# A change to a kernel

A Trainium2 kernel in raw Bass. Each change is traced through the code before it is run; then its result is given, and at the end why.

## The inputs

From the reference program:

~~~python
kernel_name = 'mk_flamingo_gated_d1_seqx_r4_0c01fd'
~~~

The reference program's inputs, by name, type and shape:

~~~text
x: float32 [16, 128, 256]
ctx_1024: float32 [16, 128, 256]
g_xattn: float32 [1]
g_ffn: float32 [1]
L0_xattn_igate_w: float32 [8, 768]
L0_xattn_igate_b: float32 [8]
L0_xattn_fgate_w: float32 [8, 768]
L0_xattn_fgate_b: float32 [8]
L0_xattn_norm_w: float32 [256]
L0_ffn_rw1: float32 [256, 1024]
L0_ffn_rb1: float32 [1024]
L0_ffn_rw2: float32 [1024, 8]
L0_ffn_rb2: float32 [8]
L0_ffn_ew1: float32 [8, 256, 1024]
L0_ffn_eb1: float32 [8, 1024]
L0_ffn_ew2: float32 [8, 1024, 256]
L0_ffn_eb2: float32 [8, 256]
~~~

## The kernel

This version passes the check below. Parts that the changes do not touch are left out, as marked.

~~~python
from contextlib import ExitStack
import numpy as np
import concourse.bass as bass
from concourse import mybir
ALU = mybir.AluOpType
ACT = mybir.ActivationFunctionType
AXX = mybir.AxisListType.X
F32 = mybir.dt.float32
F32R = mybir.dt.float32r
BF16 = mybir.dt.bfloat16
I32 = mybir.dt.int32
U32 = mybir.dt.uint32
P = 128
NB, S, C = 16, 128, 256
NH, DH = 8, 32
N = NB * S
H = 1024
NE, TOPK, CAP = 8, 2, 1024
KC = C // P
KH = H // P
PAIRS = NB // 2
TILES = (N * TOPK + NE * (P - 1)) // P
SLOTS = NE * CAP
EMPTY_ROW = SLOTS
# ... lines 25 to 31 stand in the diff
DEN_MAX = 1.0e18
GW = 32
NG = P // GW
class Count:
    def __init__(self, sem):
        self.sem, self.n = sem, 0
    def inc(self, ins):
        ins.then_inc(self.sem, 1)
        self.n += 1
# ... lines 41 to 51 left out
def has(p):
    return 0 <= p < PAIRS
def reached(eng, sem, value):
    if isinstance(value, int) and value <= 0:
        return
# ... lines 57 to 63 stand in the diff
    def dram(name, shape, dt):
        return nc.dram_tensor(name, shape, dt, kind="Internal").ap()
    m_dram = dram("m_dram", (NB, NH * S), F32)
    xf_tab = dram("xf_tab", (N + P, C), F32)
    meta_tab = dram("meta_tab", (SLOTS + P, 2), I32)
    with ExitStack() as stack:
        def sb(name, shape, dt=F32):
            return stack.enter_context(nc.sbuf_tensor(name, shape, dt))
        def sem(name):
            return stack.enter_context(nc.semaphore(name))
        ps = stack.enter_context(nc.psum_tensor("ps", [P, 8, 512], F32))
        cst_sb = sb("cst_sb", [P, 464])
# ... lines 76 to 84 stand in the diff
        far_i = sb("far_i", [P, P], BF16)
        tok_sb = sb("tok_sb", [P, NB], I32)
# ... lines 87 to 89 left out
        norm_sb = sb("norm_sb", [P, C])
        normg = sb("normg", [P, C])
        g2 = sb("g2", [P, 2])
        tg = sb("tg", [P, 2])
# ... lines 94 to 100 stand in the diff
        def part_at(name, shape, at, dt=F32):
            return nc.alloc_sbuf_tensor_at(name, shape, dt, offset=arena_at + at)
        W_BYTES = 4 * WS * KC * H
        LAST = 4 * (WS - 1) * KC * H
        w1h = part_at("w1h", [P, WS, KC, H], 0, F32R)
        w1l = part_at("w1l", [P, WS, KC, H], W_BYTES, F32R)
        w2h = part_at("w2h", [P, WS, KH, C], 2 * W_BYTES, F32R)
# ... lines 108 to 154 left out
        mask = sb("mask", [P, 2, NE], BF16)
        before = sb("before", [P, 2, NE], BF16)
        pm = sb("pm", [P, 2, 2, NE])
        pos = sb("pos", [P, 2, 2])
        over = sb("over", [P, 2, 2])
        slot = sb("slot", [P, 2, 2])
# ... lines 161 to 189 stand in the diff
        xTh = sb("xTh", [P, KC, P], F32R)
        xTl = sb("xTl", [P, KC, P], F32R)
        hTh = sb("hTh", [P, KH, P], F32R)
        hTl = sb("hTl", [P, KH, P], F32R)
        S4 = ps[:, 0:4, 0:256]
        O2 = ps[:, 4, 0:NH * (DH + 1)].rearrange("p (g n) -> p g n", g=2)
        O4 = O2.rearrange("p g (j d) -> p g j d", j=4)
        LGT = ps[:, 7, 0:2 * P]
# ... lines 198 to 203 stand in the diff
        M0 = (ps[:, 5:7, :], ps[:, bass.ds(4, 2, 3), :])
        GTS = ps[:, 6, 0:NB * 16].rearrange("p (b n) -> p b n", b=NB)
        FC = ps[:, 2, 2 * P:3 * P]
# ... lines 207 to 219 left out
        HP = ps[:, 0:2, :]
        HT = ps[:, 2:4, :].rearrange("p b (m t) -> p (b m) t", m=4)
        YP = ps[:, 4, 0:C]
        XT = ps[:, 5, 0:KC * P].rearrange("p (c t) -> p c t", c=KC)
# ... lines 224 to 228 left out
        raw_in = [sem(f"raw_in{part}") for part in range(2)]
        b2_in = sem("b2_in")
        rw1h_ready = sem("rw1h_ready")
        rw1l_ready = sem("rw1l_ready")
        w1h_ready = sem("w1h_ready")
        w1l_ready = sem("w1l_ready")
        w2h_ready = sem("w2h_ready")
        w2l_ready = sem("w2l_ready")
# ... lines 237 to 280 left out
        rows_out = sem("rows_out")
# ... lines 282 to 292 left out
        pfx_done = sem("pfx_done")
# ... lines 294 to 300 stand in the diff
        var_r, rstd_r = sem("var_r"), sem("rstd_r")
        dve_step = sem("dve_step")
        act_step = sem("act_step")
        metag_in = [sem(f"metag_in{u}") for u in range(UB)]
        metas_in = [sem(f"metas_in{u}") for u in range(UB)]
        gathered = [sem(f"gathered{u}") for u in range(UB)]
# ... lines 307 to 321 left out
        def consts(eng):
            eng.wait_ge(cst_in, 16 * N_CST)
# ... lines 324 to 340 stand in the diff
            return w[:, bass.ds(place, 1), :, :].rearrange("p a k n -> p (a k n)")
# ... lines 342 to 350 left out
        def _(sp):
# ... lines 352 to 363 left out
            sp.dma_start(tri[:], tri_in).then_inc(tri_in_s, 16)
            sp.dma_start(norm_sb[:], norm_w.partition_broadcast(P)).then_inc(norm_in, 16)
            sp.dma_start(g2[:, 0:1], g_x.partition_broadcast(P)).then_inc(norm_in, 16)
            sp.dma_start(g2[:, 1:2], g_f.partition_broadcast(P)).then_inc(norm_in, 16)
# ... lines 368 to 374 stand in the diff
            sp.dma_start(meta_tab, meta_init).then_inc(tables_init, 16)
            sp.wait_ge(setup_pool, 2)
            sp.dma_start(xf_tab[N:N + P, :], zeros[:]).then_inc(tables_init, 16)
            sp.dma_start(out[N:N + P, :], zeros[:]).then_inc(tables_init, 16)
# ... lines 379 to 386 left out
            def body(j):
                p = j - 2
                if j and has(j + 1):
                    sp.wait_ge(d_ready, 2 * j + 1)
                    load_m(j + 1, 0)
                if has(p):
                    sp.wait_ge(xf_ready, p + 1)
                    sp.dma_start(out[p * 2 * P:(p + 1) * 2 * P, :].rearrange("(b p) c -> p b c", p=P),
                                 xr[:]).then_inc(rows_out, 16)
                    sp.dma_start(xf_tab[p * 2 * P:(p + 1) * 2 * P, :].rearrange("(b p) c -> p b c", p=P),
                                 xf[:, p % 2, :, :]).then_inc(rows_out, 16)
# ... lines 398 to 414 stand in the diff
                return row, lambda: sp.dma_start(dst[:, u, :], meta_tab[bass.ds(row, P), :]).then_inc(s, 16)
            def for_gather(i, u, j):
                _, load = load_meta(i, u, meta_g, metag_in[u])
                reached(sp, gathered[u], 16 * j)
                load()
            def for_scatter(i, u, j):
                _, load = load_meta(i, u, meta_s, metas_in[u])
# ... lines 422 to 458 stand in the diff
            sp.wait_ge(rows_out, 32 * PAIRS)
        @block.tensor
        def _(pe):
            def transposes_T(g, *chunks):
                for c in chunks:
# ... lines 464 to 469 left out
                    for u in range(GB):
                        src = xn[:, g % 2, u, :] if c < 2 else pairs[:, 2 * g + u // 2, 2 + u % 2, :]
                        ins = pe.transpose(ps[:, c, u * P:(u + 1) * P], src[:, c % 2 * P:(c % 2 + 1) * P], ident[:])
# ... lines 473 to 526 left out
            def router_hidden(p, m):
# ... lines 528 to 534 left out
                for n, (w, t, k) in enumerate(terms):
                    ins = pe.matmul(RH(m), w[:, k, m * P:(m + 1) * P], t[:, k, :],
                                    start=(n == 0), stop=(n == len(terms) - 1))
                ins.then_inc(rh_done, 1)
            def router_logits(p):
                pe.wait_ge(rh_ready, KH * (p + 1))
                reached(pe, pfx_read, p)
                for half_of in range(2):
                    for n in range(NG):
                        m = NG * half_of + n
                        ins = pe.matmul(LGT[GW * n:GW * (n + 1), :], rw2_sb[:, m, :], hbuf[:, m, :],
                                        start=(half_of == 0), stop=(half_of == 1), tile_position=(0, GW * n))
                ins.then_inc(lgT_done, 1)
            def logits_back(p):
                pe.wait_ge(lgT_ready, p + 1)
                for b in range(2):
                    ins = pe.matmul(LG[:, b, :], lgT[:, b, :], fold[:, 0:NE], start=True, stop=True)
# ... lines 552 to 557 stand in the diff
                ins.then_inc(pfx_done, 1)
            def body(j):
# ... lines 560 to 639 left out
            pe.wait_ge(d_ready, 1)
# ... lines 641 to 652 stand in the diff
                for c in range(KC):
                    ins = pe.transpose(XT[:, c, :], xg[:, u, c * P:(c + 1) * P], ident[:])
# ... lines 655 to 661 stand in the diff
                    for q, (t, w, k) in enumerate(terms):
                        ins = pe.matmul(HP[:, n, :], t[:, k, :],
                                        w[:, bass.ds(place_of(code), 1), k, n * 512:(n + 1) * 512].rearrange("p a n -> p (a n)"),
                                        start=(q == 0), stop=(q == len(terms) - 1))
                ins.then_inc(l1_done, 1)
            def h_transpose(i):
                pe.wait_ge(h_act, i + 1)
                reached(pe, hpre_ready, 2 * i)
                for m in range(KH):
# ... lines 671 to 677 stand in the diff
                        pe.wait_ge(hTl_ready, 2 * i + m // 4 + 1)
                    for t, w in ((hTh, w2h), (hTh, w2l), (hTl, w2h)):
                        first, last = m == 0 and (t, w) == (hTh, w2h), m == KH - 1 and t is hTl
                        ins = pe.matmul(YP, t[:, m, :],
# ... lines 682 to 706 stand in the diff
            chain = Count(dve_step)
            def link(ins):
                chain.inc(ins)
                chain.wait(ve)
# ... lines 711 to 768 left out
            def rest_of_xfT(p):
                ve.wait_ge(xfT_ready, p + 1)
                ve.tensor_tensor(xfTl, ps[:, 5:7, 256:512],
                                 xfTh.bitcast(F32), ALU.subtract).then_inc(xfTl_ready, 1)
            def rest_of_rw1():
                late_consts(ve)
# ... lines 775 to 780 stand in the diff
                                 split_weights(w1h, place).bitcast(F32), ALU.subtract).then_inc(w1l_ready, 1)
            def rest_of_w2(e, place):
                ve.wait_ge(w2h_ready, e + 1)
                ve.tensor_tensor(split_weights(w2l, place), raw_weights(e % 2, 1),
                                 split_weights(w2h, place).bitcast(F32), ALU.subtract).then_inc(w2l_ready, 1)
# ... lines 786 to 830 left out
            def mark(p):
# ... lines 832 to 835 left out
                ve.tensor_tensor(before[:, 1, :], before[:, 0, :], mask[:, 0, :], ALU.add).then_inc(mask_ready, 1)
            def shares(p):
                ve.wait_ge(ee_ready, p + 1)
                link(ve.tensor_scalar(s1[:], ee[:], 1.0, None, ALU.add))
# ... lines 840 to 845 stand in the diff
                ve.wait_ge(pfx_read, p + 1)
                link(ve.tensor_reduce(pos[:], pm[:], AXX, ALU.add))
                link(ve.tensor_scalar(over[:], pos[:], float(CAP), float(4 * SLOTS), ALU.is_ge, ALU.mult))
# ... lines 849 to 856 left out
            def body(j):
# ... lines 858 to 867 left out
                if has(j - 1):
                    square_sums(j - 1)
                    denominators(j - 1)
# ... lines 871 to 876 stand in the diff
                    rest_of_xfT(j - 2)
# ... lines 878 to 887 left out
                if has(j - 1):
# ... lines 889 to 897 stand in the diff
            consts(ve)
            for c in range(2):
                link(ve.tensor_copy(w_gc[:, c, 0:16], w_gate[:, c, :]))
            ve.tensor_tensor(w_gc[:, 2:4, 0:16], w_gate[:, 2:4, :], w_gate[:, 4:6, :], ALU.add).then_inc(setup_dve, 1)
# ... lines 902 to 909 left out
            ve.tensor_scalar(far_i[:], ident, FAR, None, ALU.mult).then_inc(far_ready, 1)
            copy_gates(2)
            copy_gates(3)
            chain.restart(ve)
            gate_curves()
# ... lines 915 to 950 stand in the diff
                                 xTh[:].rearrange("p k t -> p (k t)").bitcast(F32), ALU.subtract).then_inc(xTl_ready, 1)
            def bias_h(i, e):
                for q in range(2):
                    if q == 0:
                        ve.wait_ge(ht_done, i + 1)
                    ms = slice(4 * q, 4 * q + 4)
                    ve.tensor_tensor(hpre[:, ms, :], HT[:, ms, :],
                                     b1[:, bass.ds(e, 1), ms].rearrange("p a m -> p (a m)").unsqueeze(2)
                                     .broadcast_to([P, 4, P]), ALU.add).then_inc(hpre_ready, 1)
            def rest_of_h(i):
                for q in range(2):
                    ve.wait_ge(hT_ready, 2 * i + q + 1)
                    ms = slice(4 * q, 4 * q + 4)
                    ve.scalar_tensor_tensor(hTl[:, ms, :], hpre[:, ms, :], 0.0, hTh[:, ms, :].bitcast(F32),
                                            ALU.max, ALU.subtract).then_inc(hTl_ready, 1)
            def bias_y(i, e):
                ve.wait_ge(l2_done, i + 1)
# ... lines 968 to 1000 stand in the diff
                for c in chunks:
                    act.wait_ge(t_done, copied(g, c))
                    act.activation(qk_chunk(g, c), ps[:, c, :].rearrange("p (a u t) -> p a u t", a=2, u=2),
                                   ACT.Copy).then_inc(qkT_ready, 1)
            def copy_v(p):
                act.wait_ge(vc_done, p + 1)
                for u in range(2):
                    ins = act.activation(v_of(2 * p + u)[:, :, 0:DH],
# ... lines 1009 to 1047 left out
            def split_rw1():
                late_consts(act)
                act.activation(rw1h.rearrange("p k h -> p (k h)"), hbuf[:].rearrange("p m t -> p (m t)"),
                               ACT.Copy).then_inc(rw1h_ready, 1)
            def split_off(part, e, place):
# ... lines 1053 to 1058 stand in the diff
            def body(j):
                def relus(p, *chunks):
# ... lines 1061 to 1068 left out
                relus(j - 3, 4, 5)
                if has(j - 1):
# ... lines 1071 to 1078 stand in the diff
                    decay(j, 1)
                relus(j - 2, 0)
                if has(j - 3):
                    gate_exp(j - 3)
                relus(j - 2, 1)
                if has(j):
# ... lines 1085 to 1094 stand in the diff
            copy_v(0)
            copy_T(2, 2, 3)
# ... lines 1097 to 1117 left out
            act.wait_ge(setup_pool, SETUP)
# ... lines 1119 to 1126 stand in the diff
                act.activation(xTh[:].rearrange("p k t -> p (k t)"), ps[:, 5, 0:KC * P], ACT.Copy).then_inc(xT_ready, 1)
            def copy_h(i):
                act.wait_ge(l1_done, i + 1)
                reached(act, ht_done, i)
                act.activation(h_sb, HP.rearrange("p b n -> p (b n)"), ACT.Copy).then_inc(h_act, 1)
            def relu_h(i):
                for q in range(2):
                    act.wait_ge(hpre_ready, 2 * i + q + 1)
                    if q == 0:
                        reached(act, l2_done, i)
                    ms = slice(4 * q, 4 * q + 4)
                    act.activation(hTh[:, ms, :], hpre[:, ms, :], ACT.Relu).then_inc(hT_ready, 1)
            def gate_y(i, u, j):
                act.wait_ge(yb_ready, i + 1)
# ... lines 1141 to 1166 stand in the diff
            pool.memset(zeros[:], 0.0).then_inc(setup_pool, 1)
            pool.memset(w_gc[:], 0.0).then_inc(setup_pool, 1)
            pool.memset(rw2_sb[:], 0.0).then_inc(setup_pool, 1)
            pool.memset(rb2_sb[:], 0.0).then_inc(setup_pool, 1)
# ... lines 1171 to 1175 left out
            def causal(p, u):
                pool_waits(pool, step, (m_bc_in[u], 16 * p))
                pool.affine_select(out=m_bc[:, u, :].rearrange("p (h s) -> p h s", h=NH),
                                   in_=m_bc[:, u, :].rearrange("p (h s) -> p h s", h=NH),
                                   pattern=[[0, NH], [1, S]], compare_op=ALU.is_ge, fill=FAR,
                                   base=0, channel_multiplier=-1).then_inc(masked, 1)
# ... lines 1182 to 1187 left out
            def body(j):
                if j and has(j):
                    causal(j, 1)
                if has(j - 1):
                    power(rs[:], vh[:], 16, var_h, rstd_h, j)
                if has(j + 1):
                    causal(j + 1, 0)
                if has(j - 4):
                    send_slots(j - 4)
                if has(j - 1):
                    power(rstd[:, 0, 0:2], vare[:, 0, 0:2], 2, var_r, rstd_r, j)
# ... lines 1199 to 1203 left out
                    pool.memset(v_part[g][:, :, :, DH], 1.0).then_inc(setup_pool, 1)
# ... lines 1205 to 1215 stand in the diff
                                        bass.IndirectOffsetOnAxis(meta_g[:, u, 0:1].bitcast(U32), 0),
                                        bounds_check=N + P - 1, oob_is_err=True).then_inc(gathered[u], 16)
# ... lines 1218 to 1223 left out
            def tile_body(j, first, left):
                for u in range(UB):
                    i = UB * j + u
                    if left is None or u + AHEAD < left:
                        gather(i + AHEAD, (u + AHEAD) % UB, j + (u + AHEAD) // UB)
# ... lines 1229 to 1235 stand in the diff
            with pool.Fori(1, TILES // UB - 2) as j:
                tile_body(j, False, None)
            tile_body(TILES // UB - 2, False, 2 * UB)
# ... lines 1239 to 1243 left out
def kernel(**inputs):
# ... lines 1245 to 1256 left out
    cst = _np.zeros((P, 464), _np.float32)
    cst[:, 0:P] = _np.eye(P)
    cst[:, P:2 * P] = -_np.triu(_np.ones((P, P)))
    cst[:, 256:264] = _np.arange(NE)
# ... lines 1261 to 1267 stand in the diff
    tri = _np.ones((P, 2, P), _np.float32)
    tri[:, 0, :] = _np.triu(_np.ones((P, P)), 1)
    a["tri"] = tri.astype(ml_dtypes.bfloat16)
# ... lines 1271 to 1284 left out
~~~

## The check

Each version is built for the chip and then run in the instruction-level simulator with its race detector on. The run must end, and the outputs must be finite and agree with the reference within bounds. A version can fail by a data race, a semaphore race, a deadlock, NaN or inf, wrong values, a read of memory that it has not written, or a refusal by the build. The simulator fills memory that was never written with NaN and refuses most reads of bytes that still belong to an earlier tile.

## Change 1, to the kernel above

~~~diff
--- before.py
+++ after.py
@@ -25,7 +25,11 @@
 UB = 3
 WS = 3
 AHEAD = 4
+NX = NE + 1
+EP = 6
+EARLY = EP * 2 * P * TOPK // NE // P
 assert TILES % UB == 0 and NB % 4 == 0 and PAIRS == NE
+assert EARLY == UB and (N * TOPK - EARLY * P + NE * (P - 1)) // P <= TILES - EARLY
 EPS_LN, EPS_DEN = 1e-5, 1e-6
 SCALE = float(DH) ** -0.5
 FAR = 1.0e30
@@ -57,7 +61,6 @@
     eng.wait_ge(sem, value)
 LAG = 4
 BODIES = PAIRS + LAG
-IDLE_MM = 56
 GB = 4
 def build(nc, x, ctx_in, g_x, g_f, wg, gb, norm_w, rw1, rb1t, rw2, rb2, ew1, eb1t, ew2, eb2,
           cst, tri_in, tokids, meta_init, out):
@@ -76,9 +79,11 @@
         ident = cst_sb[:, 0:P]
         triu_neg = cst_sb[:, P:2 * P]
         iota_e = cst_sb[:, 256:256 + NE]
-        blk_thr = cst_sb[0:1, 264:272]
-        exp_row = cst_sb[0:1, 272:280]
-        tile_id = cst_sb[0:1, 280:280 + TILES]
+        blk_thr = cst_sb[:, 264:272]
+        exp_row = cst_sb[:, 272:280]
+        tile_of = cst_sb[:, 280:281]
+        row_of_tile = cst_sb[:, 281:282]
+        follows = cst_sb[:, 282:282 + NX]
         fold = cst_sb[:, 320:336]
         cmat = cst_sb[:, 336:464]
         tri = sb("tri", [P, 2, P], BF16)
@@ -94,7 +99,7 @@
         rb1_sb = sb("rb1_sb", [P, KH])
         rw2_sb = sb("rw2_sb", [P, KH, GW])
         rb2_sb = sb("rb2_sb", [P, 1])
-        b1 = sb("b1", [P, NE, KH])
+        b1 = sb("b1", [P, NX, KH])
         pairs = sb("pairs", [P, PAIRS, 8, C])
         arena_at = (nc.sbuf_base + 31) // 32 * 32
         sb("arena", [P, 4 * WS * KC * H])
@@ -161,29 +166,31 @@
         slot_i = sb("slot_i", [P, 2, 4], I32)
         meta = sb("meta", [P, 2, 4, 2], I32)
         gT = d_sb[:].rearrange("p a n -> p (a n)").rearrange("p (g n) -> p g n", g=NB // GB)
-        cnt = sb("cnt", [1, NE])
-        blk = sb("blk", [1, NE, 8])
-        nblk = sb("nblk", [1, NE])
-        ones_r = sb("ones_r", [1, NE])
-        end = sb("end", [1, NE])
-        start = sb("start", [1, NE])
-        base = sb("base", [1, NE])
-        plan = part_at("plan", [P, 4, 512], LAST)
-        ge, gs, inr, rowc = (plan[0:1, q, 0:TILES * NE].rearrange("p (t e) -> p t e", e=NE) for q in range(4))
-        eidx = sb("eidx", [1, TILES])
-        rsum = sb("rsum", [1, TILES])
-        emp = sb("emp", [1, TILES])
-        sched_row = sb("sched_row", [1, TILES], I32)
-        sched_e = sb("sched_e", [1, TILES], I32)
-        sched_code = sb("sched_code", [1, TILES], I32)
-        after1 = sb("after1", [1, TILES])
-        after2 = sb("after2", [1, TILES])
+        top_n = sb("top_n", [P, NE])
+        top_v = sb("top_v", [P, NE])
+        top_i = sb("top_i", [P, NE], U32)
+        top_f = sb("top_f", [P, 1])
+        done_rows = sb("done_rows", [P, NE])
+        first_row = sb("first_row", [P, NX])
+        cnt = sb("cnt", [P, NX])
+        blk = sb("blk", [P, NX, 8])
+        nblk = sb("nblk", [P, NX])
+        ones_r = sb("ones_r", [P, NX])
+        end = sb("end", [P, NX])
+        start = sb("start", [P, NX])
+        base = sb("base", [P, NX])
+        ge, inr, rowc, aft = (sb(f"plan{q}", [P, NX]) for q in range(4))
+        rsum = sb("rsum", [P, 1])
+        asum = sb("asum", [P, 1])
+        plan = sb("plan", [P, 3])
+        sched = sb("sched", [1, 3, TILES], I32)
+        sched_row, sched_code, sched_pos = (sched[:, q, :] for q in range(3))
         meta_g = sb("meta_g", [P, UB, 2], I32)
         meta_s = sb("meta_s", [P, UB, 2], I32)
         w_raw = pairs[:, 0:4, :, :].rearrange("p (s l) m c -> p s l (m c)", s=2)
         work = pairs[:, 4:8, :, :].rearrange("p a m c -> p (a m c)")
-        b2 = work[:, 0:NE * C].rearrange("p (e c) -> p e c", e=NE)
-        xg, y = (work[:, q:q + UB * C].rearrange("p (u c) -> p u c", u=UB) for q in (NE * C, NE * C + UB * C))
+        b2 = work[:, 0:NX * C].rearrange("p (e c) -> p e c", e=NX)
+        xg, y = (work[:, q:q + UB * C].rearrange("p (u c) -> p u c", u=UB) for q in (NX * C, NX * C + UB * C))
         h_sb = work[:, 4096:5120]
         hpre = work[:, 5120:6144].rearrange("p (m t) -> p m t", m=KH)
         yb = work[:, 6144:6144 + C]
@@ -198,6 +205,7 @@
         LG = ps[:, 7, 256:256 + 2 * NE].rearrange("p (b e) -> p b e", b=2)
         PFX = ps[:, 7, 384:384 + 2 * NE].rearrange("p (b e) -> p b e", b=2)
         CNT = ps[:, 7, 448:448 + NE]
+        PLAN = ps[0:1, 7, 0:3 * P].rearrange("p (q t) -> p q t", q=3)
         T4 = ps[:, 5:7, 256:512].rearrange("p k (b t) -> p k b t", b=2)
         def VC(p):
             return ps[:, 6 if p in (5, 7) else 7, :].rearrange("p (b n) -> p b n", b=2)
@@ -294,7 +302,9 @@
         pfx_read = sem("pfx_read")
         slots_ready = sem("slots_ready")
         slots_sent = [sem(f"slots_sent{q}") for q in range(2)]
-        cnt_done = sem("cnt_done")
+        top_ready = sem("top_ready")
+        plan_ready = sem("plan_ready")
+        plan_done = sem("plan_done")
         sched_ready = sem("sched_ready")
         var_x, rstd_x = sem("var_x"), sem("rstd_x")
         var_h, rstd_h = sem("var_h"), sem("rstd_h")
@@ -324,17 +334,17 @@
         def late_consts(eng):
             eng.wait_ge(late_in, 16 * N_LATE)
         def tile_code(eng, i):
-            return eng.value_load(sched_code[0:1, bass.ds(i, 1)], min_val=0, max_val=3 * NE - 1)
+            return eng.value_load(sched_code[0:1, bass.ds(i, 1)], min_val=0, max_val=3 * NX - 1)
         def place_of(code):
-            return code % NE % WS
-        def load_weights(eng, e, place, parts=(0, 1)):
+            return code % NX % WS
+        def load_weights(eng, pos, expert, place, parts=(0, 1)):
             for part in parts:
-                if not (isinstance(e, int) and e == 0):
-                    eng.wait_ge(raw_in[part], 16 * e)
+                if not (isinstance(pos, int) and pos == 0):
+                    eng.wait_ge(raw_in[part], 16 * pos)
                 src, n = ((ew1, KC), (ew2, KH))[part]
                 rows = w_raw[:, bass.ds(place, 1), part, :].rearrange("p a n -> p (a n)")
                 eng.dma_start(rows.rearrange("p (k n) -> p k n", k=n),
-                              src[bass.ds(e, 1), :, :].rearrange("a (k p) n -> p (a k) n", p=P)).then_inc(raw_in[part], 16)
+                              src[bass.ds(expert, 1), :, :].rearrange("a (k p) n -> p (a k) n", p=P)).then_inc(raw_in[part], 16)
         def raw_weights(place, part):
             return w_raw[:, bass.ds(place, 1), part, :].rearrange("p a n -> p (a n)")
         def split_weights(w, place):
@@ -368,7 +378,7 @@
             sp.wait_ge(setup_pool, 4)
             for dst, src in ((tok_sb[:], tokids), (rb1_sb[:], rb1t),
                              (rw2_sb[:, :, 0:NE], rw2.rearrange("(m p) e -> p m e", p=P)),
-                             (rb2_sb[0:NE, :], rb2.unsqueeze(1)), (b1[:], eb1t),
+                             (rb2_sb[0:NE, :], rb2.unsqueeze(1)), (b1[:, 1:NX, :], eb1t),
                              (hbuf[:].rearrange("p m t -> p (m t)").rearrange("p (k h) -> p k h", k=KC),
                               rw1.rearrange("(k p) h -> p k h", p=P))):
                 sp.dma_start(dst, src).then_inc(late_in, 16)
@@ -398,17 +408,28 @@
                 if j and has(j + 1):
                     sp.wait_ge(d_ready, 2 * j + 2)
                     load_m(j + 1, 1)
-                if p in (1, PAIRS - 2):
-                    load_weights(sp, int(p > 1), int(p > 1))
-            for j in range(PAIRS + 2):
+            for j in range(PAIRS + 1):
                 body(j)
-            sp.dma_start(b2.rearrange("p e c -> p (e c)"),
+            sp.wait_ge(top_ready, 1)
+            top = sp.value_load(top_i[0:1, 0:1].bitcast(I32), min_val=0, max_val=NE - 1)
+            load_weights(sp, 0, top, 0)
+            sp.dma_start(b1[:, 0:1, :], eb1t[:, bass.ds(top, 1), :]).then_inc(b2_in, 16)
+            body(PAIRS + 1)
+            sp.dma_start(b2[:, 0, :], eb2[bass.ds(top, 1), :].rearrange("a c -> (a c)").partition_broadcast(P)).then_inc(b2_in, 16)
+            sp.dma_start(b2[:, 1:NX, :].rearrange("p e c -> p (e c)"),
                          eb2.rearrange("e c -> (e c)").partition_broadcast(P)).then_inc(b2_in, 16)
+            load_weights(sp, 1, 0, 1)
+            for q in range(2):
+                sp.wait_ge(slots_sent[q], 16 * 4 * EP // 2)
+            top_rows = meta_tab[0:SLOTS, :].rearrange("(e c) a -> e c a", c=CAP)[bass.ds(top, 1), :, :]
+            for dst, s in ((meta_g, metag_in), (meta_s, metas_in)):
+                for i in range(EARLY):
+                    sp.dma_start(dst[:, i, :], top_rows[:, i * P:(i + 1) * P, :].rearrange("e c a -> (e c) a")).then_inc(s[i], 16)
+            sp.wait_ge(gathered[0], 16)
             sp.wait_ge(w1l_ready, 1)
-            load_weights(sp, 2, 0, (0,))
+            load_weights(sp, 2, 1, 0, (0,))
             for q in range(2):
                 sp.wait_ge(slots_sent[q], 16 * 4 * PAIRS // 2)
-            sp.dma_start(meta_g[:, 0, :], meta_tab[0:P, :]).then_inc(metag_in[0], 16)
             sp.wait_ge(sched_ready, 1)
             def load_meta(i, u, dst, s):
                 row = sp.value_load(sched_row[0:1, bass.ds(i, 1)], min_val=0, max_val=SLOTS)
@@ -422,37 +443,35 @@
                 reached(sp, scattered[u], 16 * j)
                 load()
             def refill(i, part):
-                e = sp.value_load(sched_e[0:1, bass.ds(i, 1)], min_val=0, max_val=NE - 5)
+                e = sp.value_load(sched_pos[0:1, bass.ds(i, 1)], min_val=0, max_val=NX - 5)
                 sp.wait_ge((w1l_ready, w2l_ready)[part], e + 3)
-                load_weights(sp, e + 4, e % 2, (part,))
-            def tile_body(j, first, left):
-                before_code = None if first else tile_code(sp, UB * j - 1)
+                load_weights(sp, e + 4, e + 3, e % 2, (part,))
+            def tile_body(j, left):
+                before_code = tile_code(sp, UB * j - 1)
                 for u in range(UB):
                     i = UB * j + u
                     code = tile_code(sp, i)
                     if left is None or u + AHEAD < left:
                         for_gather(i + AHEAD, (u + AHEAD) % UB, j + (u + AHEAD) // UB)
                     for_scatter(i, u, j)
-                    if first and u == 0:
-                        for part, ready in enumerate((w1l_ready, w2l_ready)):
-                            sp.wait_ge(ready, 2)
-                            load_weights(sp, 3, 1, (part,))
-                    if before_code is not None:
-                        with sp.If(before_code >= 2 * NE):
-                            refill(i - 1, 1)
-                    with sp.If(code >= 2 * NE):
+                    with sp.If(before_code >= 2 * NX):
+                        refill(i - 1, 1)
+                    with sp.If(code >= 2 * NX):
                         refill(i, 0)
                     before_code = code
-            for_gather(1, 1, 0)
-            for_gather(2, 2, 0)
+            for i in range(EARLY, EARLY + AHEAD):
+                for_gather(i, i % UB, i // UB)
             sp.wait_ge(w2l_ready, 1)
-            load_weights(sp, 2, 0, (1,))
-            for_gather(3, 0, 1)
-            tile_body(0, True, None)
+            load_weights(sp, 2, 1, 0, (1,))
+            for part, ready in enumerate((w1l_ready, w2l_ready)):
+                sp.wait_ge(ready, 2)
+                load_weights(sp, 3, 2, 1, (part,))
+            sp.wait_ge(w1l_ready, 3)
+            load_weights(sp, 4, 3, 0, (0,))
             with sp.Fori(1, TILES // UB - 2) as j:
-                tile_body(j, False, None)
-            tile_body(TILES // UB - 2, False, 2 * UB)
-            tile_body(TILES // UB - 1, False, UB)
+                tile_body(j, None)
+            tile_body(TILES // UB - 2, 2 * UB)
+            tile_body(TILES // UB - 1, UB)
             for u in range(UB):
                 sp.wait_ge(scattered[u], 16 * (TILES // UB))
                 sp.wait_ge(metas_in[u], 16 * (TILES // UB))
@@ -552,6 +571,9 @@
                 ins.then_inc(lg_done, 1)
             def prefix(p):
                 pe.wait_ge(mask_ready, p + 1)
+                if p in (EP - 1, PAIRS - 1):
+                    pe.matmul(CNT, tri[:, 1, :], before[:, 1, :], start=True, stop=False)
+                    pe.matmul(CNT, tri[:, 1, :], mask[:, 1, :], start=False, stop=True)
                 for b in range(2):
                     pe.matmul(PFX[:, b, :], tri[:, 0, :], mask[:, b, :], start=True, stop=False)
                     ins = pe.matmul(PFX[:, b, :], tri[:, 1, :], before[:, b, :], start=False, stop=True)
@@ -641,12 +663,6 @@
             pe.transpose(MT, m_sb[:], ident[:]).then_inc(mt_done, 1)
             for j in range(BODIES):
                 body(j)
-            pe.wait_ge(slots_ready, PAIRS)
-            pe.matmul(CNT, tri[:, 1, :], before[:, 0, :], start=True, stop=True).then_inc(cnt_done, 1)
-            for q in range(IDLE_MM):
-                pe.matmul(ps[:, 6, :].rearrange("p (a n) -> p a n", a=2), tri[:, 1, :],
-                          tri[:].rearrange("p a n -> p (a n)").unsqueeze(1).broadcast_to([P, 2, 2 * P]),
-                          start=True, stop=True)
             def x_transpose(i, u, j):
                 pe.wait_ge(gathered[u], 16 * (j + 1))
                 reached(pe, xTl_ready, i)
@@ -655,7 +671,7 @@
                 ins.then_inc(xt_done, 1)
             def layer1(i, code):
                 pe.wait_ge(xTl_ready, i + 1)
-                pe.wait_ge(w1l_ready, code % NE + 1)
+                pe.wait_ge(w1l_ready, code % NX + 1)
                 reached(pe, h_act, i)
                 terms = [(t, w, k) for t, w in ((xTh, w1h), (xTh, w1l), (xTl, w1h)) for k in range(KC)]
                 for n in range(2):
@@ -671,7 +687,7 @@
                     ins = pe.transpose(HT[:, m, :], h_sb[:, m * P:(m + 1) * P], ident[:])
                 ins.then_inc(ht_done, 1)
             def layer2(i, code):
-                pe.wait_ge(w2l_ready, code % NE + 1)
+                pe.wait_ge(w2l_ready, code % NX + 1)
                 reached(pe, yb_ready, i)
                 for m in range(KH):
                     if m % 4 == 0:
@@ -682,25 +698,39 @@
                                         w[:, bass.ds(place_of(code), 1), m, :].rearrange("p a n -> p (a n)"),
                                         start=first, stop=last)
                 ins.then_inc(l2_done, 1)
-            def tile_body(j, first, last):
+            def plan_rows():
+                pe.wait_ge(plan_ready, 1)
+                for q in range(3):
+                    ins = pe.matmul(PLAN[:, q, :], plan[:, q:q + 1], ident[:], start=True, stop=True)
+                ins.then_inc(plan_done, 1)
+            def tile_body(j, last):
                 for u in range(UB):
                     i = UB * j + u
-                    before_code = None if first and u == 0 else tile_code(pe, i - 1)
+                    before_code = tile_code(pe, i - 1)
                     next_code = None if last and u == UB - 1 else tile_code(pe, i + 1)
                     if next_code is not None:
                         x_transpose(i + 1, (u + 1) % UB, j + (u + 1) // UB)
-                    if before_code is not None:
-                        layer2(i - 1, before_code)
+                    layer2(i - 1, before_code)
                     h_transpose(i)
                     if next_code is not None:
                         layer1(i + 1, next_code)
             x_transpose(0, 0, 0)
             layer1(0, 0)
-            pe.wait_ge(sched_ready, 1)
-            tile_body(0, True, False)
+            for i in range(EARLY):
+                x_transpose(i + 1, (i + 1) % UB, (i + 1) // UB)
+                if i:
+                    layer2(i - 1, 0)
+                h_transpose(i)
+                if i == 0:
+                    plan_rows()
+                if i + 1 < EARLY:
+                    layer1(i + 1, 0)
+                else:
+                    pe.wait_ge(sched_ready, 1)
+                    layer1(i + 1, tile_code(pe, i + 1))
             with pe.Fori(1, TILES // UB - 1) as j:
-                tile_body(j, False, False)
-            tile_body(TILES // UB - 1, False, True)
+                tile_body(j, False)
+            tile_body(TILES // UB - 1, True)
             layer2(TILES - 1, tile_code(pe, TILES - 1))
         @block.vector
         def _(ve):
@@ -775,6 +805,19 @@
                 ve.wait_ge(rw1h_ready, 1)
                 ve.tensor_tensor(rw1l.rearrange("p k h -> p (k h)"), hbuf[:].rearrange("p m t -> p (m t)"),
                                  rw1h.rearrange("p k h -> p (k h)").bitcast(F32), ALU.subtract).then_inc(rw1l_ready, 1)
+            def round_w1(e, place):
+                ve.wait_ge(raw_in[0], 16 * (e + 1))
+                ve.tensor_copy(split_weights(w1h, place), raw_weights(e % 2, 0)).then_inc(w1h_ready, 1)
+            def fullest():
+                link(ve.max(top_v[:], top_n[:]))
+                ve.max_index(top_i[:], top_v[:], top_n[:]).then_inc(top_ready, 1)
+                ve.wait_ge(top_ready, 1)
+                link(ve.tensor_copy(top_f[:], top_i[:, 0:1]))
+                link(ve.tensor_scalar(done_rows[:], iota_e, top_f[:, 0:1], float(EARLY * P), ALU.is_equal, ALU.mult))
+                ve.memset(first_row[:, 0:1], 0.0)
+                ve.memset(cnt[:, 0:1], float(P))
+                link(ve.memset(ones_r[:], 1.0))
+                link(ve.tensor_tensor(first_row[:, 1:NX], exp_row, done_rows[:], ALU.add))
             def rest_of_w1(e, place):
                 ve.wait_ge(w1h_ready, e + 1)
                 ve.tensor_tensor(split_weights(w1l, place), raw_weights(e % 2, 0),
@@ -840,6 +883,8 @@
                 link(ve.reciprocal(pr[:, :, 0:1], s1[:]))
                 link(ve.tensor_tensor(pr[:, :, 1:2], ee[:], pr[:, :, 0:1], ALU.mult))
                 ve.wait_ge(pfx_done, p + 1)
+                if p in (EP - 1, PAIRS - 1):
+                    link(ve.tensor_copy(top_n[:], CNT))
                 ve.tensor_tensor(pm[:], oh[:], PFX.unsqueeze(2).broadcast_to([P, 2, 2, NE]),
                                  ALU.mult).then_inc(pfx_read, 1)
             def place(p):
@@ -871,6 +916,8 @@
                     head_var(j - 1)
                 if has(j - 4):
                     place(j - 4)
+                if j == PAIRS + 2:
+                    rest_of_w1(0, 0)
                 if has(j - 1):
                     weigh_heads(j - 1)
                 if has(j - 2):
@@ -889,9 +936,11 @@
                     residual(j - 1)
                     res_var(j - 1)
                 if j == PAIRS + 1:
-                    rest_of_w1(0, 0)
+                    round_w1(0, 0)
                 if has(j - 3):
                     shares(j - 3)
+                if j - 3 == EP - 1:
+                    fullest()
             ve.wait_ge(setup_pool, 6)
             group_var(0)
             norm_group(0)
@@ -915,36 +964,27 @@
             rest_of_rw1()
             for j in range(BODIES):
                 body(j)
-            ve.wait_ge(cnt_done, 1)
-            link(ve.tensor_copy(cnt[:], CNT[0:1, :]))
-            link(ve.tensor_tensor(blk[:], cnt[:].unsqueeze(2).broadcast_to([1, NE, 8]),
-                                  blk_thr[:].unsqueeze(1).broadcast_to([1, NE, 8]), ALU.is_gt))
-            link(ve.tensor_reduce(nblk[:], blk[:], AXX, ALU.add))
-            link(ve.memset(ones_r[:], 1.0))
-            link(ve.tensor_tensor_scan(end[:], ones_r[:], nblk[:], 0.0, ALU.mult, ALU.add))
-            link(ve.tensor_tensor(start[:], end[:], nblk[:], ALU.subtract))
-            link(ve.scalar_tensor_tensor(base[:], start[:], -float(P), exp_row[:], ALU.mult, ALU.add))
-            def over_e(a):
-                return a.unsqueeze(1).broadcast_to([1, TILES, NE])
-            ti = tile_id[:].unsqueeze(2).broadcast_to([1, TILES, NE])
-            link(ve.tensor_tensor(ge, ti, over_e(end[:]), ALU.is_ge))
-            link(ve.tensor_tensor(gs, ti, over_e(start[:]), ALU.is_ge))
-            link(ve.tensor_tensor(inr, gs, ge, ALU.subtract))
-            link(ve.tensor_reduce(eidx[:], ge, AXX, ALU.add))
-            link(ve.tensor_tensor(ge, ti, over_e(start[:]), ALU.is_equal))
-            link(ve.tensor_reduce(after1[:], ge[:, :, 0:NE - 2], AXX, ALU.add))
-            link(ve.tensor_reduce(after2[:], ge[:, :, 0:NE - 4], AXX, ALU.add))
-            link(ve.tensor_tensor(after1[:], after1[:], after2[:], ALU.add))
-            link(ve.scalar_tensor_tensor(rowc, ti, float(P), over_e(base[:]), ALU.mult, ALU.add))
-            link(ve.tensor_tensor(rowc, rowc, inr, ALU.mult))
-            link(ve.tensor_reduce(rsum[:], rowc, AXX, ALU.add))
-            link(ve.tensor_scalar(emp[:], eidx[:], float(NE), float(EMPTY_ROW), ALU.is_ge, ALU.mult))
-            link(ve.tensor_tensor(sched_row[:], rsum[:], emp[:], ALU.add))
-            link(ve.tensor_scalar(eidx[:], eidx[:], float(NE - 1), None, ALU.min))
-            link(ve.tensor_copy(sched_e[:], eidx[:]))
-            ve.scalar_tensor_tensor(sched_code[:], after1[:], float(NE), eidx[:],
-                                    ALU.mult, ALU.add).then_inc(sched_ready, 1)
-            ve.wait_ge(sched_ready, 1)
+            def plan_tiles():
+                link(ve.scalar_tensor_tensor(cnt[:, 1:NX], top_n[:], float(CAP), done_rows[:], ALU.min, ALU.subtract))
+                link(ve.tensor_tensor(blk[:], cnt[:].unsqueeze(2).broadcast_to([P, NX, 8]),
+                                      blk_thr.unsqueeze(1).broadcast_to([P, NX, 8]), ALU.is_gt))
+                link(ve.tensor_reduce(nblk[:], blk[:], AXX, ALU.add))
+                link(ve.tensor_tensor_scan(end[:], ones_r[:], nblk[:], 0.0, ALU.mult, ALU.add))
+                chain.inc(ve.tensor_scalar(ge[:], end[:], tile_of, None, ALU.is_le))
+                link(ve.tensor_tensor(start[:], end[:], nblk[:], ALU.subtract))
+                chain.inc(ve.scalar_tensor_tensor(base[:], start[:], -float(P), first_row[:], ALU.mult, ALU.add))
+                chain.inc(ve.scalar_tensor_tensor(inr[:], start[:], tile_of, ge[:], ALU.is_le, ALU.subtract))
+                chain.inc(ve.scalar_tensor_tensor(aft[:], start[:], tile_of, follows, ALU.is_equal, ALU.mult))
+                link(ve.tensor_reduce(plan[:, 2:3], ge[:, 0:NE], AXX, ALU.add))
+                chain.inc(ve.tensor_reduce(asum[:], aft[:], AXX, ALU.add))
+                link(ve.scalar_tensor_tensor(rowc[:], base[:], row_of_tile, inr[:], ALU.add, ALU.mult))
+                chain.inc(ve.tensor_tensor(plan[:, 1:2], asum[:], plan[:, 2:3], ALU.add))
+                link(ve.tensor_reduce(rsum[:], rowc[:], AXX, ALU.add))
+                ve.scalar_tensor_tensor(plan[:, 0:1], ge[:, NE:NX], float(EMPTY_ROW), rsum[:],
+                                        ALU.mult, ALU.add).then_inc(plan_ready, 1)
+            def plan_to_ints():
+                ve.wait_ge(plan_done, 1)
+                ve.tensor_copy(sched[:], PLAN[:, :, 0:TILES]).then_inc(sched_ready, 1)
             def rest_of_x(i):
                 ve.wait_ge(xT_ready, i + 1)
                 ve.tensor_tensor(xTl[:].rearrange("p k t -> p (k t)"), ps[:, 5, 0:KC * P],
@@ -968,33 +1008,44 @@
                 reached(ve, y_ready, i)
                 ve.tensor_tensor(yb, YP, b2[:, bass.ds(e, 1), :].rearrange("p a c -> p (a c)"),
                                  ALU.add).then_inc(yb_ready, 1)
-            def tile_body(j, first, last):
-                before_code = None if first else tile_code(ve, UB * j - 1)
+            def tile_body(j, last):
+                before_code = tile_code(ve, UB * j - 1)
                 for u in range(UB):
                     i = UB * j + u
                     code = tile_code(ve, i)
                     if not (last and u == UB - 1):
                         rest_of_x(i + 1)
-                    if before_code is not None:
-                        bias_y(i - 1, before_code % NE)
-                    bias_h(i, code % NE)
+                    bias_y(i - 1, before_code % NX)
+                    bias_h(i, code % NX)
                     rest_of_h(i)
-                    if before_code is not None:
-                        with ve.If(before_code >= NE):
-                            rest_of_w2(before_code % NE + 2, place_of(before_code + 2))
-                    with ve.If(code >= NE):
-                        rest_of_w1(code % NE + 2, place_of(code + 2))
+                    with ve.If(before_code >= NX):
+                        rest_of_w2(before_code % NX + 2, place_of(before_code + 2))
+                    with ve.If(code >= NX):
+                        rest_of_w1(code % NX + 2, place_of(code + 2))
                     before_code = code
-            rest_of_w2(0, 0)
-            ve.wait_ge(b2_in, 16)
-            rest_of_w1(1, 1)
             rest_of_x(0)
-            rest_of_w2(1, 1)
-            tile_body(0, True, False)
+            plan_tiles()
+            ve.wait_ge(b2_in, 48)
+            for i in range(EARLY):
+                rest_of_x(i + 1)
+                if i:
+                    bias_y(i - 1, 0)
+                bias_h(i, 0)
+                if i == 0:
+                    plan_to_ints()
+                    rest_of_w2(0, 0)
+                rest_of_h(i)
+                if i == 0:
+                    rest_of_w1(1, 1)
+                elif i == 1:
+                    rest_of_w2(1, 1)
+                else:
+                    rest_of_w1(2, 2)
+            ve.wait_ge(sched_ready, 1)
             with ve.Fori(1, TILES // UB - 1) as j:
-                tile_body(j, False, False)
-            tile_body(TILES // UB - 1, False, True)
-            bias_y(TILES - 1, tile_code(ve, TILES - 1) % NE)
+                tile_body(j, False)
+            tile_body(TILES // UB - 1, True)
+            bias_y(TILES - 1, tile_code(ve, TILES - 1) % NX)
         @block.scalar
         def _(act):
             def copy_T(g, *chunks):
@@ -1053,6 +1104,13 @@
                 act.wait_ge(raw_in[part], 16 * (e + 1))
                 w, ready = ((w1h, w1h_ready), (w2h, w2h_ready))[part]
                 act.activation(split_weights(w, place), raw_weights(e % 2, part), ACT.Copy).then_inc(ready, 1)
+            def split_off_half(part, e, place, half_of):
+                act.wait_ge(raw_in[part], 16 * (e + 1))
+                w, ready = ((w1h, w1h_ready), (w2h, w2h_ready))[part]
+                cols = slice(half_of * KC * H // 2, (half_of + 1) * KC * H // 2)
+                ins = act.activation(split_weights(w, place)[:, cols], raw_weights(e % 2, part)[:, cols], ACT.Copy)
+                if half_of:
+                    ins.then_inc(ready, 1)
             def gate_exp(p):
                 act.wait_ge(diff_ready, p + 1)
                 act.activation(ee[:], dd[:], ACT.Exp).then_inc(ee_ready, 1)
@@ -1071,8 +1129,12 @@
                     square_o(j - 1, 1)
                     copy_o(j - 1, 1)
                 relus(j - 3, 6, 7)
+                if j == PAIRS + 2:
+                    split_off_half(1, 0, 0, 0)
                 if has(j - 3):
                     copy_lgT(j - 3)
+                if j == PAIRS + 2:
+                    split_off_half(1, 0, 0, 1)
                 if has(j - 2):
                     copy_xfT(j - 2)
                 if j and has(j):
@@ -1085,10 +1147,6 @@
                     copy_o(j, 0)
                     square_o(j, 0)
                 relus(j - 2, 2, 3)
-                if j == PAIRS:
-                    split_off(0, 0, 0)
-                if j == PAIRS + 2:
-                    split_off(1, 0, 0)
             copy_T(0, 2, 3)
             copy_T(1, 2, 3)
             copy_T(0, 0, 1)
@@ -1119,8 +1177,6 @@
             for j in range(BODIES):
                 body(j)
             act.wait_ge(rh_done, KH * PAIRS)
-            split_off(0, 1, 1)
-            split_off(1, 1, 1)
             def copy_x(i):
                 act.wait_ge(xt_done, i + 1)
                 reached(act, l1_done, i)
@@ -1141,26 +1197,34 @@
                 act.wait_ge(metas_in[u], 16 * (j + 1))
                 act.activation(y[:, u, :], yb, ACT.Copy,
                                scale=meta_s[:, u, 1:2].bitcast(F32)).then_inc(y_ready, 1)
-            def tile_body(j, first, last):
+            def tile_body(j, last):
                 for u in range(UB):
                     i = UB * j + u
                     code = tile_code(act, i)
                     copy_h(i)
                     if not (last and u == UB - 1):
                         copy_x(i + 1)
-                    with act.If(code >= NE):
-                        split_off(0, code % NE + 2, place_of(code + 2))
-                    if not (first and u == 0):
-                        gate_y(i - 1, (u - 1) % UB, j if u else j - 1)
+                    with act.If(code >= NX):
+                        split_off(0, code % NX + 2, place_of(code + 2))
+                    gate_y(i - 1, (u - 1) % UB, j if u else j - 1)
                     relu_h(i)
-                    with act.If(code >= NE):
-                        split_off(1, code % NE + 2, place_of(code + 2))
+                    with act.If(code >= NX):
+                        split_off(1, code % NX + 2, place_of(code + 2))
             copy_x(0)
+            for i in range(EARLY):
+                copy_h(i)
+                copy_x(i + 1)
+                if i != 1:
+                    split_off(0, (1, None, 2)[i], (1, None, 2)[i])
+                if i:
+                    gate_y(i - 1, i - 1, 0)
+                relu_h(i)
+                if i != 1:
+                    split_off(1, (1, None, 2)[i], (1, None, 2)[i])
             act.wait_ge(sched_ready, 1)
-            tile_body(0, True, False)
             with act.Fori(1, TILES // UB - 1) as j:
-                tile_body(j, False, False)
-            tile_body(TILES // UB - 1, False, True)
+                tile_body(j, False)
+            tile_body(TILES // UB - 1, True)
             gate_y(TILES - 1, UB - 1, TILES // UB - 1)
         @block.gpsimd
         def _(pool):
@@ -1205,11 +1269,6 @@
             pool.wait_ge(setup_dve, 1)
             pool.wait_ge(tables_init, 48)
             step.restart(pool)
-            for j in range(BODIES):
-                body(j)
-            for q in range(2):
-                pool.wait_ge(slots_sent[q], 16 * 4 * PAIRS // 2)
-            pool.wait_ge(rows_out, 32 * PAIRS)
             def gather(i, u, j):
                 pool_waits(pool, step, (metag_in[u], 16 * (j + 1)), (xt_done, i - 2))
                 pool.indirect_dma_start(xg[:, u, :], None, xf_tab,
@@ -1229,7 +1288,13 @@
                     if not (first and u == 0):
                         scatter(i - 1, (u - 1) % UB, j if u else j - 1)
                 step.restart(pool)
-            for i in range(AHEAD):
+            for j in range(BODIES):
+                body(j)
+                if j == PAIRS + 1:
+                    pool.wait_ge(rows_out, 32 * PAIRS)
+                if j > PAIRS:
+                    gather(j - PAIRS - 1, j - PAIRS - 1, 0)
+            for i in range(EARLY, AHEAD):
                 gather(i, i % UB, i // UB)
             step.restart(pool)
             tile_body(0, True, None)
@@ -1261,7 +1326,9 @@
     cst[:, 264:272] = _np.arange(8) * P
     cst[:, 264] = -1
     cst[:, 272:280] = _np.arange(NE) * CAP
-    cst[:, 280:280 + TILES] = _np.arange(TILES)
+    cst[:, 280] = _np.arange(P) - (EARLY - 1)
+    cst[:, 281] = P * cst[:, 280]
+    cst[:, 282:282 + NX] = NX * ((_np.arange(NX) + 2 < NX) + 0.0 + (_np.arange(NX) + 4 < NX))
     cst[:, 320:336] = _np.tile(_np.eye(GW, 16), (NG, 1))
     cst[:, 336:464] = _np.eye(P) - _np.kron(_np.eye(P // DH), _np.ones((DH, DH))) / DH
     a["cst"] = cst
~~~

### Trace

1. Hunks in order.
   - Constants: NX=9, EP=6, EARLY=3; IDLE_MM goes.
   - Constant views become 128 partitions wide; `b1` grows to NX.
   - Planner buffers become [P, ...], with `sched` [1,3,TILES], `b2` grown to NX rows and `xg`/`y` shifted inside `work`.
   - PSUM `PLAN` in bank 7; semaphores `top_ready`, `plan_ready`, `plan_done`.
   - SP: weight loads by position and expert, early meta loads, refills.
   - PE: `CNT` inside `prefix`, the `slots_ready` wait and idle matmuls removed, `plan_rows`, early tiles.
   - Vector: `round_w1`, `fullest`, `plan_tiles`, `plan_to_ints`, early tiles.
   - Scalar: `split_off_half`, early tiles. Pool: gathers 0..2 inside the bodies. Host: `cst` columns 280..290.

2. Arithmetic. TILES = (4096+1016)//128 = 39 and EARLY = 6*2*128*2//8//128 = 3. After six pairs 3072 assignments lie in 8 experts, so the fullest has at least 384 rows, which is three full tiles and below CAP. The rest needs at most (4096-384+1016)//128 = 36 tiles, exactly 39-3. An expert left with zero rows still takes one block (threshold -1): (3712+7*127+128)/128 = 36.9, still 36.

3. `CNT` source. `prefix(5)` multiplies ones with `before[:, 1, :]` and `mask[:, 1, :]`; the second is the last half-pair, so the sum is the inclusive total. Does `start=True` in bank 7 clear an open group? PE completes in order and the CNT group ends before PFX starts; LGT and LG are finished. Vector copies CNT after `pfx_done` and before the instruction that increments `pfx_read`, the value the next `router_logits` waits for. The copy shares PFX's window, so no collision.

4. `fullest` runs in Vector body 8. `max` is linked, `max_index` increments `top_ready`, Vector waits, then `top_f` is copied. All partitions hold the same counts. The memsets of `first_row[:, 0:1]` and `cnt[:, 0:1]` carry no increment; the linked memset behind them on the strict FIFO does, and its wait comes before any reader. `cnt` column 0 and columns 1..8 are both written before `blk` reads.

5. Planner values. `tile_of` = p-2. Row p=2 gives 0: `start[0]`=0, `end[0]`=1, so position 0, code 18. Rows 0 and 1 are negative: `ge`=0, position 0. Row 3 gives 1: position 1, row = `exp_row + done_rows`. Past the end, `ge[:, 8]`=1 gives EMPTY_ROW, `inr`=0, position 8. `follows` gives 18 for positions 0..4, 9 for 5 and 6, 0 for 7 and 8. This matches `refill`'s bound NX-5 = 4. Unlinked increments: `ge` is waited by the `start` link; `base`, `inr`, `aft` by the `plan[:, 2:3]` link; `asum` by the `rowc` link; `plan[:, 1:2]` by the `rsum` link. All close.

6. `PLAN` matmuls: [128,1] by identity gives [1,128] each, 384 columns of one bank, fp32 integers at most 8192 times one. `plan` is written on all partitions, so no NaN enters. Earlier bank 7 readers end before `plan_ready`. Vector reads after `plan_done` and PE does not return to the bank.

7. The removed `pe.wait_ge(slots_ready, PAIRS)`. What still guards banks 0..5? `router_logits(7)` waits `rh_ready` 64, `logits_back(7)` waits `lgT_ready` 8, `prefix(7)` waits `mask_ready` 8. Only PFX and CNT remain unread in bank 7, and layer1 and XT use banks 0, 1, 5. Closed.

8. Early meta reads. SP waits `slots_sent[q]` 192, three pairs times four DMAs times 16. Could pair 6 fill that count? `send_slots(6)` is in Pool body 10, behind `gather(0)`, which needs `metag_in[0]`, issued after these waits. So no mixing. The other five meta loads may overlap pair 6 scatters into `meta_tab`. Do bytes meet? SP reads positions 0..383 of expert top; later pairs write that expert only at positions of at least its count, hence 384 or more. Disjoint.

9. Gathers. Pool waits `rows_out` 256 after body 9; SP issues the last rows in body 9, after `top_ready` from Vector body 8, which needs nothing later from SP. SP body 8 has already issued the rows of pair 6. `xg` is `work[2304:3072]`, `b2` ends at 2304, `y` ends at 3840, `h_sb` starts at 4096. The `b2` loads follow `xf_ready` 8. `b1` column 0 and both `b2` loads give `b2_in` 48, waited for in full.

10. Early loop and deadlock. PE layer1(0), x_transpose(1), h_transpose(0), plan_rows; Vector rest_of_x(1), bias_h(0), plan_to_ints. Of the gathers, `sched_ready` depends only on 0 and 1. SP then loads meta 3..6; `for_gather(6)` needs gathered[0]=32, gather 3, which needs `xt_done` 1. PE needs gather 3 at i=2. SP's weight waits: `w2l_ready` 1, then 2 and 2, then `w1l_ready` 3, from Vector i=0, 1, 2. Scalar splits 1 at i=0 and 2 at i=2, raw loads 1 and 2 being issued in time. No cycle.

11. Weights. Position 0 is rounded by Vector, counted `w1h_ready` 1; Scalar's next increment follows `l1_done` 1, which follows `w1l_ready` 1, so it is ordered. Tile 3 (code 19) splits position 3 into place 21%9%3=0 after `l1_done` 4, when position 0's layer1 is over; its part 1 follows `h_transpose(3)`, issued after `layer2(2)`. Tile_body(1) starts with code 18 of tile 2: refill of part 1 for position 4, expert 3, place 0, matching the hand-issued part 0. Middle refills keep e+4, expert e+3. Last code is at most 8, no refill.

12. Arena use. `round_w1` and `rest_of_w1(0, 0)` come a body later than the writes they replace, and place 1 later too. `split_off_half` writes w2h place 0 slightly earlier in body 10, after relus of pair 7; the regions of w2h place 0 lie in lines left out. Place 2 is written after `l1_done` 3, when Pool, Vector and Scalar are past the bodies or bound by rows already gathered.

13. Legality. `top_v` and `top_i` are 8 wide, `top_i` is U32; scalar operands are [P,1] fp32; one PSUM input per Vector instruction. Buffer growth is small, since many [1, TILES] rows vanish. The semaphore total cannot be formed.

14. Forecast: no fault is established. The riskiest new access is the read of `top_rows` beside later slot scatters, closed by the 384-row bound and by `gather(0)` standing before `send_slots(6)`. What remains is the unseen arena layout and dynamic access forms at build. A pass is expected.

Verdict before the run: it passes the check (chance of passing: 80 in 100).

### Result

The version passed the check. It also gave the right result on a Trainium2 chip.

## Why change 1 passed

A near version failed with a data race:

~~~text
PsumBankConflict: PSUM bank conflict (core 0): PE WRITE(ps) and the earlier DVE READ(ps) both use PSUM bank 7, partitions 0-31, and nothing orders them: the earlier instruction is DVE instruction #331 and engine PE is only synchronized with DVE instructions through #330.
Prior Instruction I-4698 : DVE TensorCopy wait:S[pfx_done]>=6 out=[dt.float32@top_n_set:[[8, 128], [1, 8]]] in=[dt.float32@ps_set+4032:[[4096, 128], [1, 8]]]  update:S[dve_step]++1
[cut]
~~~

From that version to this one:

~~~diff
--- before.py
+++ after.py
@@ -810,6 +810,4 @@
                 ve.tensor_copy(split_weights(w1h, place), raw_weights(e % 2, 0)).then_inc(w1h_ready, 1)
             def fullest():
-                ve.wait_ge(pfx_done, EP)
-                link(ve.tensor_copy(top_n[:], CNT))
                 link(ve.max(top_v[:], top_n[:]))
                 ve.max_index(top_i[:], top_v[:], top_n[:]).then_inc(top_ready, 1)
@@ -886,4 +884,6 @@
                 link(ve.tensor_tensor(pr[:, :, 1:2], ee[:], pr[:, :, 0:1], ALU.mult))
                 ve.wait_ge(pfx_done, p + 1)
+                if p in (EP - 1, PAIRS - 1):
+                    link(ve.tensor_copy(top_n[:], CNT))
                 ve.tensor_tensor(pm[:], oh[:], PFX.unsqueeze(2).broadcast_to([P, 2, 2, NE]),
                                  ALU.mult).then_inc(pfx_read, 1)
@@ -966,5 +966,5 @@
                 body(j)
             def plan_tiles():
-                link(ve.scalar_tensor_tensor(cnt[:, 1:NX], CNT, float(CAP), done_rows[:], ALU.min, ALU.subtract))
+                link(ve.scalar_tensor_tensor(cnt[:, 1:NX], top_n[:], float(CAP), done_rows[:], ALU.min, ALU.subtract))
                 link(ve.tensor_tensor(blk[:], cnt[:].unsqueeze(2).broadcast_to([P, NX, 8]),
                                       blk_thr.unsqueeze(1).broadcast_to([P, NX, 8]), ALU.is_gt))
~~~

The most fragile place is bank 7, which holds both `CNT` and the router's `LGT`. In `shares`, `link(ve.tensor_copy(top_n[:], CNT))` stands between `ve.wait_ge(pfx_done, p + 1)` and the `tensor_tensor` that increments `pfx_read`. `router_logits(p)` waits through `reached(pe, pfx_read, p)`. So `pfx_read` = 6 reaches PE only after the count has been copied.

In the near version the copy stood in `fullest()`, after `shares(5)` had already raised `pfx_read` to 6. Its added `ve.wait_ge(pfx_done, EP)` orders the copy after PE's count, but holds back no later PE write. The message says this: the read at `ps_set+4032` (7*512+448, which is `CNT`) is #331, and PE is synchronized only through #330, likely the `pm` multiply. The PE write on partitions 0-31 is likely `LGT[0:32]` of `router_logits(6)`; the message does not name it.

The rule is in the message and in the Trainium skill's PSUM page: two engines may not use one bank and quadrant together, even at different columns. If the two accesses meet in time, the read can be wrong and the run completes with an error status, so the near version could fail on the chip too (not run). This version passed the simulator and gave the right result on the chip.

The trace in hindsight. The forecast was right. Step 3 decided it: the copy comes before the increment that the next `router_logits` waits for, which is exactly the order the near version lacked. Recounted: `slots_sent` 16*4*6//2 = 192, `rows_out` 32*8 = 256, `b2_in` 3*16 = 48, code 19 for tile 3, and 4729/128 = 36.9. Step 14 ranked the `top_rows` read as riskiest, while the near run failed at `CNT`; step 3 had already closed that. Step 12 rested on the left-out arena layout, and step 13 could not total the semaphores. The pass settles both doubts for this version.

To carry over. When a change adds a Vector read of a PSUM bank that PE reuses, check that the read completes before the increment that frees the bank for PE; a wait on PE's earlier result does not hold PE back.
